# A change to a kernel

A Trainium2 kernel in Tile. Each change is traced through the code before it is run; then its result is given, and at the end why.

## The inputs

From the reference program:

~~~python
kernel_name = 'mk_adj_preln_d4_adj_64_70db6f'
~~~

The reference program's inputs, by name, type and shape:

~~~text
x: float32 [4096, 64]
adj: float32 [4096, 4096]
L0_gnn_intent_embeds: float32 [4096, 32]
L0_gnn_W_sp: float32 [6, 64, 32]
L0_gnn_a_sp: float32 [6, 64]
L0_gnn_W_int: float32 [2, 64, 32]
L0_gnn_a_int: float32 [2, 64]
L0_gnn_W_out: float32 [256, 64]
L0_gnn_a_out: float32 [128]
L1_gnn_r: float32 [1]
L1_gnn_w_att: float32 [128, 1]
L1_gnn_b_att: float32 [1]
L2_gnn_W: float32 [128, 64]
L2_gnn_b: float32 [64]
L3_gnn_weight: float32 [64, 64]
L3_gnn_bias: float32 [64]
~~~

## The kernel

This version passes the check below. Parts that the changes do not touch are left out, as marked.

~~~python
import math
from itertools import zip_longest
from contextlib import ExitStack, contextmanager
import concourse.bass as bass
import concourse.tile as tile
from concourse import bass_isa, mybir
from concourse.masks import make_identity
from concourse._compat import with_exitstack
F32 = mybir.dt.float32
BF16 = mybir.dt.bfloat16
F16 = mybir.dt.float16
F8 = mybir.dt.float8e4
I32 = mybir.dt.int32
# ... lines 14 to 19 left out
PSUM = bass.MemoryType.PSUM
DRAM = bass.MemoryType.DRAM
RMAX = bass_isa.ReduceOp.max
P = 128
N = 4096
NB = N // P
D = 64
G = 512
NG = N // G
GB = G // P
JT = 4
NQ = NB // JT
ALPHA = 0.2
LN_EPS = 1e-5
# ... lines 34 to 41 left out
ONE_EXP = float(1 << 23)
LMAX = 400.0
DIST_S = float(1 << 13)
A_MAX = float(D)
DIST_K = 0.55
DIST_B = 3.0
DIST_MAX = 0.75
F_SQ = -0.03703006834951923
# ... lines 50 to 57 stand in the diff
SHIFT_Z = 40.0
VAL = float(1 << 14)
LO = float(1 << 11)
# ... lines 61 to 64 left out
def general_kernel(
    ctx: ExitStack,
# ... lines 67 to 84 left out
):
    nc = tc.nc
    NH, F, O = W_sp.shape[0] + W_int.shape[0], W_sp.shape[1], W_sp.shape[2]
    HS = W_sp.shape[0]
    HI = W_int.shape[0]
    DI = intentT.shape[0]
# ... lines 91 to 93 left out
    D1 = D + 1
    cpool = ctx.enter_context(tc.tile_pool(name="const", bufs=1))
    npool = ctx.enter_context(tc.tile_pool(name="nodes", bufs=1))
    spool = ctx.enter_context(tc.tile_pool(name="small", bufs=2))
# ... lines 98 to 106 left out
    eps_t = const(LN_EPS, "eps_t")
# ... lines 108 to 125 left out
    def layernorm_relu():
        with tc.tile_pool(name="ln", bufs=1) as wide:
            layernorm_relu_in(wide)
    def layernorm_relu_in(wide):
# ... lines 130 to 135 left out
        var = small("ln_var")
        nc.vector.tensor_reduce(var, sq, AX.X, ALU.add)
        nc.scalar.activation(var, var, AF.Sqrt, bias=eps_t, scale=1.0 / D)
# ... lines 139 to 142 left out
        ps = pool.tile([P, G], F32, name="tr", tag="misc")
# ... lines 144 to 147 left out
        ps = pool.tile([P, G], F32, name="row", tag="misc")
# ... lines 149 to 156 left out
        st = pool.tile([width, G], F32, name="sums", tag="sums", bufs=2)
        nc.scalar.copy(st, acc)
        ps = ps_pool.tile([P, GB, width], F32, name="sumsT", tag="misc")
# ... lines 160 to 212 left out
        nc.scalar.activation(dst, t, AF.Exp, scale=1.0 - ALPHA)
    with ExitStack() as l0:
# ... lines 215 to 235 left out
        with ExitStack() as ha:
            hp = ha.enter_context(tc.tile_pool(name="heads", bufs=1))
            work = ha.enter_context(tc.tile_pool(name="hwork", bufs=2))
            ps_acc = ha.enter_context(tc.tile_pool(name="ps_acc", bufs=6, space=PSUM))
# ... lines 240 to 293 left out
            f2 = hp.tile([P, NB, NH], F32, name="f2")
# ... lines 295 to 319 left out
            for g in range(NG):
# ... lines 321 to 331 left out
                accs = [
# ... lines 333 to 350 left out
                for b in range(GB):
                    pt = ps.tile([P, NH // 2, P], F32, name="pairsT", tag="misc")
# ... lines 353 to 388 left out
        with ExitStack() as oa:
            hp = oa.enter_context(tc.tile_pool(name="outatt", bufs=1))
            work = oa.enter_context(tc.tile_pool(name="owork", bufs=2))
            ps_acc = oa.enter_context(tc.tile_pool(name="ps_oacc", bufs=2, space=PSUM))
# ... lines 393 to 422 left out
    with ExitStack() as l1:
        lp = l1.enter_context(tc.tile_pool(name="l1", bufs=1))
        wide = l1.enter_context(tc.tile_pool(name="l1wide", bufs=2))
        work = l1.enter_context(tc.tile_pool(name="l1work", bufs=3))
        ps_acc = l1.enter_context(tc.tile_pool(name="ps_vacc", bufs=2, space=PSUM))
        ps_dist = l1.enter_context(tc.tile_pool(name="ps_dist", bufs=2, space=PSUM))
        ps = l1.enter_context(tc.tile_pool(name="ps_l1", bufs=2, space=PSUM))
# ... lines 430 to 478 left out
        nc.scalar.activation(la, zn, AF.Ln, bias=one_t, scale=1.0)
# ... lines 480 to 483 left out
        left = dot(h, wab[:, 0:1, :].to_broadcast([P, NB, D]), "left")
# ... lines 485 to 488 left out
        XQ = lp.tile([P, NB, D1], F32, name="XQ")
# ... lines 490 to 494 left out
        for dst, scale, fill in (
            (XA, 1.0, lambda t: (nc.vector.memset(t[:, :, D], 1.0),
                                 nc.vector.tensor_copy(t[:, :, D + 1], a))),
            (LDn, m2c, lambda t: (nc.vector.memset(t[:, :, D], 1.0),
                                  nc.vector.tensor_scalar(t[:, :, D + 1], a, c2, None, ALU.mult))),
            (LDs, -2.0, lambda t: (nc.vector.tensor_copy(t[:, :, D], a),
# ... lines 501 to 513 left out
        VQ = lp.tile([P, NB, D1], F32, name="VQ")
# ... lines 515 to 580 left out
        un = norm_of(dot(u, u, "uu"), "un")
        nc.vector.tensor_scalar(un, un, sqc, None, ALU.mult)
        arg = small("arg")
# ... lines 584 to 611 left out
    with ExitStack() as l2:
        lp = l2.enter_context(tc.tile_pool(name="l2", bufs=1))
        work = l2.enter_context(tc.tile_pool(name="l2work", bufs=2))
        ps_acc = l2.enter_context(tc.tile_pool(name="ps_nacc", bufs=2, space=PSUM))
        ps = l2.enter_context(tc.tile_pool(name="ps_l2", bufs=3, space=PSUM))
# ... lines 617 to 664 left out
    with ExitStack() as l3:
        lp = l3.enter_context(tc.tile_pool(name="l3", bufs=1))
        work = l3.enter_context(tc.tile_pool(name="l3work", bufs=3))
        ps_acc = l3.enter_context(tc.tile_pool(name="ps_sacc", bufs=2, space=PSUM))
        ps = l3.enter_context(tc.tile_pool(name="ps_l3", bufs=2, space=PSUM))
# ... lines 670 to 684 left out
        after = lp.tile([P, P], BF16, name="after")
# ... lines 686 to 702 left out
        for g in range(NG):
            acc = ps_acc.tile([D, G], F32, name="sacc", tag="sacc")
            later = None
            for q in reversed(range(NQ)):
# ... lines 707 to 709 left out
                for t in reversed(range(JT)):
# ... lines 711 to 717 left out
                    if j > 0:
                        now = work.tile([P, G], BF16, name="later", tag="later")
# ... lines 720 to 723 left out
                        later = now
# ... lines 725 to 769 left out
):
    nc = tc.nc
    NH, F, O = W_sp.shape[0] + W_int.shape[0], W_sp.shape[1], W_sp.shape[2]
    HS = W_sp.shape[0]
    HI = W_int.shape[0]
    DI = intentT.shape[0]
# ... lines 776 to 778 left out
    D1 = D + 1
    fpool = top.enter_context(tc.tile_pool(name="flag", bufs=1))
    again = fpool.tile([P, 1], I32, name="again")
    ctx = ExitStack()
    cpool = ctx.enter_context(tc.tile_pool(name="const", bufs=1))
    npool = ctx.enter_context(tc.tile_pool(name="nodes", bufs=1))
    spool = ctx.enter_context(tc.tile_pool(name="small", bufs=2))
# ... lines 786 to 792 left out
    def const(value, name):
        t = consts[:, len(const_names) : len(const_names) + 1]
        const_names.append(name)
        nc.vector.memset(t, value)
        return t
    eps_t = const(LN_EPS, "eps_t")
# ... lines 799 to 804 left out
    x = npool.tile([P, NB, D], F32, name="x")
    halves = [slice(b, b + NB // 2) for b in range(0, NB, NB // 2)]
    def load_x(form="(b p) f -> p b f"):
        for bs in halves:
# ... lines 809 to 815 stand in the diff
            t,
            adjT[q * JT * P : (q + 1) * JT * P, g * G : (g + 1) * G].rearrange(
# ... lines 818 to 822 left out
    def in_order():
# ... lines 824 to 826 left out
        start = next(k for k in reversed(range(len(traced))) if traced[k] is mark) + 1
# ... lines 828 to 840 left out
    def over(col, width):
        return col.unsqueeze(2).to_broadcast([P, col.shape[1], width])
    def load_rows(pool, c):
        raw = pool.tile([P, HW], F32, name="raw", tag="raw", bufs=2)
        nc.sync.dma_start(raw, adjT[c % NB * P : (c % NB + 1) * P, c // NB * HW : (c // NB + 1) * HW])
        return raw
    def check_rows(raw, at):
        nc.vector.scalar_tensor_tensor(
            raw, raw, 0.0, raw, ALU.is_gt, ALU.not_equal, accum_out=bad[:, at : at + 1]
# ... lines 850 to 859 stand in the diff
        nc.vector.tensor_reduce(mean, x[:, bs], AX.X, ALU.add)
        yield False
        nc.vector.tensor_scalar(mean, mean, 1.0 / D, None, ALU.mult)
        nc.vector.tensor_tensor(hb, x[:, bs], over(mean, D), ALU.subtract)
        yield False
        sq = wide.tile([P, nb, D], F32, name="ln_sq", tag=tag)
        if act:
            nc.scalar.activation(sq, hb, AF.Square)
        else:
            nc.vector.tensor_tensor(sq, hb, hb, ALU.mult)
# ... lines 870 to 878 stand in the diff
        with ExitStack() as ln:
            wide = pool or ln.enter_context(tc.tile_pool(name="ln", bufs=2))
            for bs in halves:
                for _ in norm_steps(bs, wide, tag, act=pool is None):
                    pass
    def transpose_to(dst, src, cols, pool, engine_copy):
        ps = pool.tile([P, G], F32, name="tr", tag="misc")
        for b, s in enumerate(src):
            nc.tensor.transpose(ps[:cols, b * P : (b + 1) * P], s, ident)
        engine_copy(dst, ps[:cols, : len(src) * P])
    def row_of(cols, pool):
        ps = pool.tile([P, G], F32, name="row", tag="misc")
# ... lines 891 to 897 left out
    def by_node(acc, width, pool, ps_pool):
        st = pool.tile([width, G], F32, name="sums", tag="sums", bufs=2)
        nc.scalar.copy(st, acc)
        ps = ps_pool.tile([P, GB, width], F32, name="sumsT", tag="misc")
# ... lines 902 to 914 left out
    with ExitStack() as l0:
# ... lines 916 to 1007 left out
        later = [[(mask_d[q][1].bitcast(F8), edges_of(q, 1))] for q in range(NQ)]
# ... lines 1009 to 1029 left out
        def staggered(*streams):
            live, left = [], list(streams)
# ... lines 1032 to 1092 left out
        def value_part(hd, yb, yc, bs, src, s, pz):
            nc.vector.tensor_tensor(pz, src, over(fz[:, s, bs, hd], O), ALU.mult)
            yield 1
            if s == 0 and hd >= HS:
                parts = [yb[:, c, bs] for c in range(3)]
# ... lines 1098 to 1117 left out
        def factor_parts(i, fs):
            nc.vector.tensor_scalar(fs, fz[:, i], VAL, None, ALU.mult)
            yield 1
            parts = [fd[:, :, :, 3 * i + c] for c in range(3)]
# ... lines 1122 to 1126 left out
        with ExitStack() as pa:
            hp = pa.enter_context(tc.tile_pool(name="prep", bufs=1))
# ... lines 1129 to 1165 left out
            rows = spool.tile([P, 1], F32, name="rows")
# ... lines 1167 to 1172 left out
            now = value_tiles()
# ... lines 1174 to 1261 left out
        with ExitStack() as ha:
            hp = ha.enter_context(tc.tile_pool(name="heads", bufs=2))
# ... lines 1264 to 1266 left out
            ps_acc = ha.enter_context(tc.tile_pool(name="ps_acc", bufs=1, space=PSUM))
# ... lines 1268 to 1291 left out
            for hf in range(2):
# ... lines 1293 to 1301 left out
                for hd in range(NH):
# ... lines 1303 to 1321 left out
                    if hf == 0 and hd + 1 < NH:
# ... lines 1323 to 1325 left out
                        now = value_tiles()
                        coming = value_steps(hd + 1, *now, zt, free[2])
                    elif hf == 0 or hd + 1 < NH:
                        now = value_tiles()
# ... lines 1330 to 1340 left out
                    parts = [(accB, yb[:, c]) for c in range(3)]
                    if spatial:
                        parts = [(a, yb[:, c].bitcast(F16)) for c, a in enumerate((accB, accL))]
# ... lines 1344 to 1445 left out
                        pf = ps.tile([P, GB, NS, NH], F32, name="pf", tag="misc")
# ... lines 1447 to 1481 left out
                    def finish_unit(hf=hf, hd=hd, ev=ev, fme=fme):
# ... lines 1483 to 1487 left out
                            pt = ps.tile([P, GB, NS, O], F32, name="pt", tag="misc")
# ... lines 1489 to 1507 left out
                        pt = by_block(2)
# ... lines 1509 to 1555 left out
        lq = ctx.enter_context(tc.tile_pool(name="l1", bufs=1))
# ... lines 1557 to 1583 left out
        a, pc, pm, pinv, pabs, left, nrb = (
            lq.tile([P, NB], F32, name=n) for n in ("a", "pc", "pm", "pinv", "pabs", "left", "nrb")
        )
        XQ = who[:, :, 0:D1]
        XA_all, LD_all = (lq.tile([P, N], F32, name=n) for n in ("XAf", "LDf"))
# ... lines 1589 to 1598 left out
        def layer1_nodes(bs, work, aug):
            n = bs.stop - bs.start
            yield from norm_steps(bs, work, "fat")
            hb = h[:, bs]
            def fat(name):
                return work.tile([P, n, D], F32, name=name, tag="fat")
# ... lines 1605 to 1669 left out
        def layer1_sides(bs, ps, aug):
            for b0 in range(bs.start, bs.stop, OB):
                sides = (XC, C_XL, P), (LC, C_XH, P), (XH, C_XH2, KA), (LH, C_XH3, KA)
                for i, (dst, c, cols) in enumerate(sides):
                    pt = ps.tile([P, OB * P], F16, name="trd", tag="misc")
# ... lines 1675 to 1681 left out
        def layer1_scores(work, ps):
            parts = work.tile([P, 3, NB], F32, name="parts", bufs=1)
# ... lines 1684 to 1692 left out
            pt = ps.tile([3 * NB, P], F32, name="ppt", tag="misc")
            nc.tensor.transpose(pt, parts.rearrange("p c b -> p (c b)"), ident)
            rows = work.tile([3 * NB, P], BF16, name="prows", bufs=1)
# ... lines 1696 to 1700 left out
        NK = HO2 // G
        OB = HO2 // P
        with ExitStack() as ob:
            hp = ob.enter_context(tc.tile_pool(name="outatt", bufs=1))
            work = ob.enter_context(tc.tile_pool(name="owork", bufs=2))
            ps_acc = ob.enter_context(tc.tile_pool(name="ps_oacc", bufs=6, space=PSUM))
# ... lines 1707 to 1745 left out
            with in_order():
# ... lines 1747 to 1768 left out
                def parts(g, i):
# ... lines 1770 to 1827 left out
            def finish_unit(u, evs):
# ... lines 1829 to 1849 left out
                for k in range(NK):
# ... lines 1851 to 1867 left out
                    b0 = u * OB + k * GB
# ... lines 1869 to 1871 left out
            for u in range(4):
                us = slice(u * HO2, (u + 1) * HO2)
                hs = slice((u % 2) * HO2, (u % 2 + 1) * HO2)
# ... lines 1875 to 1879 left out
                for q in range(NQ):
# ... lines 1881 to 1888 left out
                    for t in range(0, JT, 2):
# ... lines 1890 to 1901 left out
                        for acc, Y, E in products:
                            for i in range(2):
                                for k in range(NK):
                                    sums = nc.tensor.matmul(
# ... lines 1906 to 1929 left out
                    if q == 0 and pending:
                        finish_unit(*pending)
                        beside = layer1_nodes(slice((u - 1) * OB, u * OB), work, aug)
# ... lines 1933 to 1946 left out
                for k in range(NK):
# ... lines 1948 to 1956 left out
                    evs.append(ev)
                pending = (u, evs)
            with behind(sums.ins):
                layer1_sides(slice(0, NB - OB), ps, aug)
            finish_unit(*pending)
            for _ in layer1_nodes(slice(NB - OB, NB), work, aug):
                pass
            layer1_sides(slice(NB - OB, NB), ps, aug)
# ... lines 1965 to 1974 left out
    nc.vector.scalar_tensor_tensor(tmp, left, -1.0, left, ALU.mult, ALU.max)
# ... lines 1976 to 1990 left out
    nc.vector.tensor_scalar(w2_, wall[:, 4:5], LMAX, None, ALU.is_gt)
    nc.vector.tensor_tensor(w1, w1, w2_, ALU.add)
# ... lines 1993 to 1999 stand in the diff
        nc.vector.tensor_scalar(rb, nrb, -1.0, None, ALU.mult)
        noid = fp.tile([P, P], BF16, name="noid")
# ... lines 2002 to 2004 left out
            nc.gpsimd.memset(one3[r : r + 3, :], 1.0)
        work = es.enter_context(tc.tile_pool(name="pfwork", bufs=2))
# ... lines 2007 to 2013 stand in the diff
            ps_l = ss.enter_context(tc.tile_pool(name="ps_l", bufs=2, space=PSUM))
            ps_f = ss.enter_context(tc.tile_pool(name="ps_f", bufs=2, space=PSUM))
            ps_a = ss.enter_context(tc.tile_pool(name="ps_a", bufs=1, space=PSUM))
            def ways(gi, gj):
                return [(gj, gi)] if gi == gj else [(gj, gi), (gi, gj)]
            def load_edges(gi, gj):
                for src, tgt in ways(gi, gj):
# ... lines 2021 to 2025 left out
            def score_pair(src, tgt, b0):
                if b0 == 0:
# ... lines 2028 to 2030 left out
                for b in range(b0, b0 + 2):
# ... lines 2032 to 2035 left out
                    pls.append(pl)
                for k, pl in enumerate(pls):
                    rs = slice(k * O, (k + 1) * O)
                    nc.tensor.matmul(
                        pl, lhsT=one3[rs], rhs=MOV[rs, grp(tgt)], start=False, stop=True
                    )
                for k, pl in enumerate(pls):
                    j = src * GB + b0 + k
                    nc.scalar.activation(
                        sg[:, b0 + k, :], pl, AF.Sigmoid, bias=rb[:, j : j + 1], scale=1.0
                    )
            def distance(gi, gj, b):
                if b == 0:
                    far[gi, gj] = work.tile([P, GB, G], F32, name="yt", tag="yt", bufs=3)
                js = slice((gj * GB + b) * P, (gj * GB + b + 1) * P)
# ... lines 2051 to 2053 left out
                nc.scalar.activation(
# ... lines 2055 to 2057 left out
                    bias=nb_t,
# ... lines 2059 to 2078 left out
            def turn(gi, gj, t0):
                F_, v = far[gi, gj], sig[gi, gj]
                for t in range(t0, t0 + 2):
                    pf = ps_f.tile([P, G], F32, name="pf", tag="pf")
# ... lines 2083 to 2086 left out
                    nc.vector.scalar_tensor_tensor(
                        v[:, t, :], pf, F_K3, v[:, t, :], ALU.add, ALU.mult
                    )
            def add_up(acc, low, row, src, w, start, stop):
                cols, r, n = (slice(0, D), low, D) if row is None else (slice(D1 - 32, D1), row, 32)
                nc.tensor.matmul(
                    acc[r : r + n, :], lhsT=XQ[:, src, cols], rhs=w, start=start, stop=stop
                )
            def sums(gi, gj, t0):
                if t0 == 0:
                    if gj == 0:
                        accs[gi] = ps_a.tile([P, G], F32, name="acci", tag="acci")
                    accs["j"] = ps_a.tile([P, G], F32, name="accj", tag="accj")
                acci, accj, w = accs[gi], accs["j"], sig[gj, gi]
                if gi == gj:
                    j = gj * GB + t0
                    last = t0 + 2 == GB
                    add_up(accj, 0, None, j, w[:, t0], t0 == 0, last)
                    add_up(acci, D, None, j + 1, w[:, t0 + 1], gi == 0 and t0 == 0, last)
                    return
                v = sig[gi, gj]
                for c in range(t0, t0 + 2):
                    add_up(accj, 0, None, gi * GB + c, v[:, c], c == 0, c == GB - 1)
                    add_up(acci, D, None, gj * GB + c, w[:, c], gj == 0 and c == 0, False)
            def last_column(gi, gj, t0):
                acci, accj, w = accs[gi], accs["j"], sig[gj, gi]
                if gi == gj:
                    for b in range(GB) if t0 else ():
                        j = gj * GB + b
                        r = b // 2 * 32
                        if b % 2:
                            add_up(acci, 0, r, j, w[:, b], gi == 0, True)
                        else:
                            add_up(accj, 0, D + r, j, w[:, b], True, True)
                    return
                v = sig[gi, gj]
                for k in range(2):
                    c = t0 + k
# ... lines 2125 to 2142 stand in the diff
            with in_order():
                for n in range(-2, len(jobs) + 1):
                    done, now, soon, later = (job(n + k) for k in range(-1, 3))
                    if later and n + 2 > 0:
                        load_edges(*later)
                    for s in range(4):
# ... lines 2149 to 2153 left out
                        if s % 2 == 0 and now and now[0] != now[1]:
                            turn(*now, s)
                        if s % 2 and now:
                            sums(*now, s - 1)
                        if s == 2 and now:
                            last_column(*now, 0)
                        if later:
# ... lines 2161 to 2175 stand in the diff
            return wide.tile([P, n], F32, name=name, tag=name)
# ... lines 2177 to 2183 stand in the diff
                    pt[:, b, :], lhsT=VT[:, c : c + P], rhs=fold_v, start=True, stop=True
                )
            gs = slice(g * GB, (g + 1) * GB)
            nc.vector.tensor_tensor(VQ[:, gs, :], pt, over(pabs[:, gs], D1), ALU.mult)
            yield False
        t = fat("xv")
# ... lines 2190 to 2195 left out
        nc.vector.scalar_tensor_tensor(g, xu, m2c, VQ[:, bs, D], ALU.mult, ALU.add)
        nc.vector.tensor_tensor(g, g, pinv[:, bs], ALU.mult)
        t = fat("xg")
        nc.vector.tensor_tensor(t, hb, over(g, D), ALU.mult)
        yield False
        nc.vector.tensor_tensor(V, V, t, ALU.subtract)
        t = fat("vv")
# ... lines 2203 to 2205 left out
        nc.vector.tensor_tensor(xu, xu, g, ALU.subtract)
        nc.vector.tensor_tensor(xu, xu, f[:, bs], ALU.mult)
        uu, un, arg = scal("uu"), scal("un"), scal("arg")
# ... lines 2209 to 2219 stand in the diff
        nc.vector.tensor_tensor(uu, uu, arg, ALU.mult)
        nc.vector.tensor_tensor(xu, xu, arg, ALU.mult)
        num, den, one2, pp = scal("mnum"), scal("mden"), scal("one2"), scal("pp")
        nc.vector.tensor_scalar(one2, xu, p2c, 1.0, ALU.mult, ALU.add)
        nc.vector.tensor_tensor(den, ac2[:, bs], uu, ALU.mult)
        nc.vector.tensor_tensor(den, den, one2, ALU.add)
        nc.vector.tensor_scalar(den, den, MIN_NORM, None, ALU.max)
        nc.vector.scalar_tensor_tensor(pp, xu, 2.0, ab, ALU.mult, ALU.add)
# ... lines 2228 to 2239 stand in the diff
        nc.vector.tensor_tensor(V, V, over(arg, D), ALU.mult)
        yield False
        t = fat("xn")
        nc.vector.tensor_tensor(t, hb, over(num, D), ALU.mult)
        yield False
        nc.vector.tensor_tensor(V, V, t, ALU.add)
# ... lines 2246 to 2257 stand in the diff
        nc.vector.tensor_reduce(qsel, ids, AX.X, ALU.add)
        bsel = cp.tile([P, NB], F32, name="bsel")
        nc.vector.tensor_reduce(bsel, ids.rearrange("p q c -> p c q"), AX.X, ALU.add)
        fold_h = cp.tile([P, D], F32, name="fold_h")
        nc.vector.scalar_tensor_tensor(
            fold_h, ident[:, D:], 1.0 / LO, ident[:, 0:D], ALU.mult, ALU.add
        )
        cnt16 = cp.tile([P, G], BF16, name="cnt16")
        ps = es.enter_context(tc.tile_pool(name="ps_l23", bufs=2, space=PSUM))
        lp = es.enter_context(tc.tile_pool(name="l2f", bufs=1))
        work = es.enter_context(tc.tile_pool(name="l2fwork", bufs=2))
# ... lines 2269 to 2274 left out
        for i, unit in enumerate((1.0 / VALH, 1.0 / (LO * VALH))):
            half = w2e[i * D : (i + 1) * D, :]
            nc.gpsimd.dma_start(half, W2[D : 2 * D, :])
            nc.gpsimd.tensor_scalar(half, half, unit, None, ALU.mult)
        w3 = lp.tile([D, D], F32, name="w3f")
        nc.gpsimd.dma_start(w3, W3)
        b3t = lp.tile([P, D], F32, name="b3f")
        nc.gpsimd.dma_start(b3t, b3.unsqueeze(0).to_broadcast([P, D]))
# ... lines 2283 to 2292 stand in the diff
            in_=ones,
            pattern=[[-1, P]],
            compare_op=ALU.is_gt,
            fill=0.0,
# ... lines 2297 to 2321 stand in the diff
            return tc.issue_after(ready[-1].ins)
        with not_before_nodes():
            lat = lp.tile([P, P], BF16, name="lat")
            nc.vector.memset(lat, 0.0)
            for q in range(4):
                qs = slice(q * O, (q + 1) * O)
                nc.vector.tensor_copy(lat[qs, qs], aft[qs, qs])
            lat_all = lp.tile([P, O], BF16, name="lat_all")
            for q in range(4):
                qs = slice(q * O, (q + 1) * O)
# ... lines 2332 to 2341 left out
            pm3 = ps.tile([P, D], F32, name="pm3", tag="misc")
# ... lines 2343 to 2345 left out
            nc.scalar.activation(M3, M3, AF.Sqrt, scale=1.03 * D)
            nc.vector.tensor_scalar(M3, M3, 1e-30, None, ALU.max)
            Q3 = lp.tile([P, 1], F32, name="Q3")
            nc.vector.reciprocal(Q3, M3)
            nc.vector.tensor_scalar(w3, w3, Q3[0:D], VAL, ALU.mult, ALU.mult)
            fold_3 = lp.tile([P, D], F32, name="fold_3f")
            nc.vector.tensor_scalar(fold_3, fold_h, M3, 2.0**27 / VAL, ALU.mult, ALU.mult)
# ... lines 2353 to 2359 stand in the diff
                D,
                ps,
                nc.scalar.copy,
            )
        def layer2_group(b0, part, deg):
            bs = slice(b0, b0 + GB)
            pz = ps.tile([P, GB, 2 * D], F32, name="pz", tag="misc")
            for b in range(GB):
                c = (b0 + b) * P
# ... lines 2369 to 2389 left out
            nc.scalar.activation(nrm, nrm, AF.Sqrt)
            yield
            nc.vector.reciprocal(nrm, nrm)
# ... lines 2393 to 2396 left out
            for wait in norm_steps(bs, work, "sq2"):
                if wait:
                    yield
            hT = work.tile([D, G], F32, name="hT3", tag="hT3")
            transpose_to(hT, [h[:, b, :] for b in range(b0, b0 + GB)], D, ps, nc.scalar.copy)
            yield
            pu = ps.tile([P, GB, D], F32, name="psup", tag="misc")
# ... lines 2404 to 2407 left out
            nc.scalar.copy(SS[:, bs, 0, :], pu)
            yield
            lo = work.tile([P, GB, D], F32, name="lo3", tag="lo3")
            nc.vector.tensor_tensor(lo, pu, SS[:, bs, 0, :], ALU.subtract)
            nc.scalar.activation(SS[:, bs, 1, :], lo, AF.Copy, scale=LO)
            nc.gpsimd.tensor_tensor(xg, xg, b3t.unsqueeze(1).to_broadcast([P, GB, D]), ALU.add)
        def rows_of_edges(width):
            m = work.tile([P, JT * HW], U8, name="m2", tag="m2", bufs=3)
            return m.rearrange("p (t i) -> p t i", i=width)
        def in_turn(one, other):
# ... lines 2418 to 2425 stand in the diff
                nc.vector.tensor_scalar(late_x[lo, hf], pl[hi], VBITS, None, ALU.min)
# ... lines 2427 to 2433 stand in the diff
                for t in range(JT):
                    j = q * JT + t
                    for k in range(NS):
                        nc.tensor.matmul(
# ... lines 2438 to 2445 stand in the diff
                    for k in range(NS):
                        nc.tensor.matmul(
# ... lines 2448 to 2455 stand in the diff
            nc.gpsimd.tensor_copy(cnt16, cf)
            ev = [work.tile([P, G], F32, name="ev2", tag="ev2", bufs=NS) for _ in range(NS)]
            for k in range(NS):
                (nc.vector.tensor_copy if k % 2 else nc.scalar.copy)(ev[k], accs[k])
            pl = ps.tile([P, G], F32, name="plate", tag="misc")
            nc.tensor.matmul(pl, lhsT=lat, rhs=cnt16, start=True, stop=True)
            rank_rows(pl, 0)
            pd = ps.tile([P, GB, NS], F32, name="pdeg", tag="misc")
# ... lines 2464 to 2469 left out
            nc.vector.reciprocal(deg, deg)
            in_turn_all(*(layer2_group(g * GB, ev[g], deg[:, g, :]) for g in range(NS)))
            pl = ps_acc.tile([P, G], F32, name="plate1", tag="nacc")
            def segment(k):
                acc, dc = (ps_acc.tile([P, G], F32, name=n, tag="nacc") for n in ("nacc", "dc"))
                m8 = [rows_of_edges(G).bitcast(F8) for _ in range(2)]
                for q in range(NQ):
# ... lines 2477 to 2481 left out
                for j in range(NB):
                    nc.tensor.matmul(
                        acc,
                        lhsT=HH[:, j].rearrange("p s d -> p (s d)"),
# ... lines 2486 to 2507 left out
                pd = ps.tile([P, GB], F32, name="pdeg1", tag="misc")
# ... lines 2509 to 2517 left out
                nc.vector.tensor_scalar(deg, pd, 1.0, 1.0, ALU.add, ALU.max)
                nc.vector.reciprocal(deg, deg)
# ... lines 2520 to 2531 stand in the diff
            pvs = {ik: ps_v.tile([P, G], F32, name="pv", tag="pv") for ik in both[:-1]}
            pool, tag = (ps, "misc") if u else (ps_v, "pv")
# ... lines 2534 to 2552 left out
        def clamp(pvs, most):
            w = work.tile([P, 2, HO2], I16, name="w3b", tag="w3b")
            for i, k in both:
                wk = w[:, i, k * G : (k + 1) * G]
                if k or most and i:
# ... lines 2558 to 2561 left out
        def add_up(u, j0, w):
            if j0 == 0:
                accs[u] = [ps_acc.tile([P, G], F32, name="sacc", tag="sacc") for _ in range(NK)]
            for i, j in enumerate(range(j0, j0 + 2)):
# ... lines 2566 to 2576 left out
            for k, acc in enumerate(accs.pop(u)):
                (nc.vector.tensor_copy if k else nc.scalar.copy)(ev[:, k, :], acc)
            return u, ev
        def bring(u, ev):
            for k in range(NK):
                b0 = (u * NK + k) * GB
                pn = ps.tile([P, GB, D], F32, name="pn3", tag="misc")
# ... lines 2584 to 2592 left out
                nc.vector.tensor_tensor(og, pn, x[:, b0 : b0 + GB, :], ALU.add)
                nc.sync.dma_start(
                    out[b0 * P : (b0 + GB) * P, :].rearrange("(b p) f -> p b f", p=P), og
                )
        with in_order():
            for n in range(4 * PAIRS):
                u, j0 = n // PAIRS, n % PAIRS * 2
                if j0 % (2 * JT) == 0:
                    q, at = j0 // JT, u % 2 * HO2
                    edges = rows_of_edges(HO2)
                    for i in range(2):
                        nc.sync.dma_start(
                            edges[:, i * JT : (i + 1) * JT],
# ... lines 2606 to 2628 stand in the diff
            wide = es.enter_context(tc.tile_pool(name="finwide", bufs=2))
            VT = vp.tile([P, N], F32, name="VT")
            fold_v = vp.tile([P, D1], F32, name="fold_v")
            nc.vector.tensor_copy(fold_v[:, 0:D], ident[:, 0:D])
# ... lines 2633 to 2640 stand in the diff
            )
            nc.vector.tensor_scalar(f, pm, hrow, None, ALU.mult)
            nc.vector.tensor_tensor(f, f, pc, ALU.mult)
            nc.vector.tensor_tensor(f2, f, f, ALU.mult)
            nc.vector.tensor_tensor(pf, f, pc, ALU.mult)
# ... lines 2646 to 2652 stand in the diff
    ctx.close()
    general = nc.values_load(again[0:1, 0:1], min_val=0, max_val=1)
    with tc.If(general == 1):
# ... lines 2656 to 2682 left out
def kernel(**inputs):
# ... lines 2684 to 2686 left out
    from concourse import mybir as _mybir
    from concourse.bass_utils import run_bass_kernel_spmd as _run
    nc = _bacc.Bacc("TRN2", target_bir_lowering=False, num_devices=1)
    arrays, args = {}, []
    for name in _INS:
# ... lines 2692 to 2694 left out
        args.append(nc.dram_tensor(f"in_{name}_dram", a.shape, _mybir.dt.from_np(a.dtype), kind="ExternalInput").ap())
    for i, (shape, dtype) in enumerate(_OUTS):
        dt = _mybir.dt.from_np(_np.dtype(dtype))
        args.append(nc.dram_tensor(f"out_{i}_dram", shape, dt, kind="ExternalOutput").ap())
# ... lines 2699 to 2703 left out
~~~

## The check

Each version is built for the chip and then run in the instruction-level simulator with its race detector on. The run must end, and the outputs must be finite and agree with the reference within bounds. A version can fail by a data race, a semaphore race, a deadlock, NaN or inf, wrong values, a read of memory that it has not written, or a refusal by the build. The simulator fills memory that was never written with NaN and refuses most reads of bytes that still belong to an earlier tile. Tile gives a tile its slot at its first write; tiles of one tag take their slots in the order in which the code first writes them, while other ready work may be reordered; a deadlock over slots is found when the kernel is built. The race detector takes semaphore waits and drains, with what follows from them, as order. Queue order serves between TensorE's matmuls and transposes, except in the row-tile case below; on another engine it does not order a compute instruction's write after an earlier compute instruction's read, whatever the distance. It also counts as data races, when nothing orders them, two engines on one PSUM bank and 32-partition quadrant, reads included; two matmuls from different row tiles of one tiling mode into one bank and quadrant; and two Pool instructions in which different Q7 cores both read or both write the same 16 partitions, the cores being counted from each operand's start partition. A wait on an engine's compute instruction covers its earlier compute instructions. Most reads of SBUF or PSUM bytes last written under another tensor's name are refused, padding included.

## Change 1, to the kernel above

~~~diff
--- before.py
+++ after.py
@@ -50,8 +50,11 @@
 F_K1 = 0.010207503250773534
 F_K3 = 0.00035329103868535786
 F_C = 1186.920286584489
+ROOT_BITS = float(0x5F3759DF)
 HW = N // 2
 NS = HW // G
+QB = NB // 4
+CHECKS_3 = 29
 HB = NB // 2
 EDGE = 56.0
 EDGES4 = 0x38383838
@@ -809,7 +812,7 @@
             nc.sync.dma_start(x[:, bs], x_in.rearrange(form, p=P)[:, bs])
     load_x("(p b) f -> p b f")
     h = npool.tile([P, NB, D], F32, name="h")
-    bad = npool.tile([P, 2 * NB + 2 + NB // 2], F32, name="bad")
+    bad = npool.tile([P, 2 * NB + 2 + CHECKS_3], F32, name="bad")
     def load_adj(apool, g, q):
         t = apool.tile([P, JT, G], F32, name="adj", tag="adj")
         nc.sync.dma_start(
@@ -850,10 +853,21 @@
         )
     def count_odd(pool, c):
         check_rows(load_rows(pool, c), c)
-    todo = iter(range(2 * NB))
+    todo = list(range(2 * NB))
     def small(name, width=NB):
         return spool.tile([P, width], F32, name=name, tag=name)
-    def norm_steps(bs, wide, tag, act=True):
+    def inverse_root(name, v, pool):
+        y, t = (pool.tile([P, v.shape[1]], F32, name=n, tag=n) for n in (name, name + "t"))
+        nc.vector.tensor_scalar(
+            y.bitcast(I32), v.bitcast(I32), -0.5, ROOT_BITS, ALU.mult, ALU.add
+        )
+        for _ in range(3):
+            nc.gpsimd.tensor_tensor(t, y, y, ALU.mult)
+            nc.gpsimd.tensor_tensor(t, t, v, ALU.mult)
+            nc.gpsimd.tensor_scalar(t, t, -0.5, 1.5, ALU.mult, ALU.add)
+            nc.gpsimd.tensor_tensor(y, y, t, ALU.mult)
+        return y
+    def norm_steps(bs, wide, tag, act=True, beside=False):
         nb = bs.stop - bs.start
         hb = h[:, bs]
         mean = small("ln_mean", NB // 2)[:, 0:nb]
@@ -870,9 +884,15 @@
         yield act
         var = small("ln_var", NB // 2)[:, 0:nb]
         nc.vector.tensor_reduce(var, sq, AX.X, ALU.add)
-        nc.scalar.activation(var, var, AF.Sqrt, bias=eps_t, scale=1.0 / D)
-        yield True
-        nc.vector.reciprocal(var, var)
+        if beside:
+            nc.gpsimd.tensor_scalar(var, var, 1.0 / D, LN_EPS, ALU.mult, ALU.add)
+            yield True
+            var = inverse_root("ln_root", var, wide)
+            yield True
+        else:
+            nc.scalar.activation(var, var, AF.Sqrt, bias=eps_t, scale=1.0 / D)
+            yield True
+            nc.vector.reciprocal(var, var)
         nc.vector.scalar_tensor_tensor(hb, hb, 0.0, over(var, D), ALU.max, ALU.mult)
         yield False
     def layernorm_relu(pool=None, tag="wide"):
@@ -1993,7 +2013,7 @@
     nc.vector.tensor_scalar(w1, w1, 0.0, None, ALU.is_gt)
     nc.vector.tensor_copy(again, w1)
     general = nc.values_load(again[0:1, 0:1], min_val=0, max_val=1)
-    def pairs_fast(es, VT):
+    def pairs_fast(es, VT, nodes):
         fp = es.enter_context(tc.tile_pool(name="pf", bufs=1))
         one3 = fp.tile([P, P], BF16, name="one3")
         rb = fp.tile([P, NB], F32, name="rb")
@@ -2007,7 +2027,8 @@
         nc.scalar.preload_act_table_set("sigmoid_and_others")
         def grp(g):
             return slice(g * G, (g + 1) * G)
-        jobs = [(gi, gj) for gi in range(NG) for gj in range(gi + 1)]
+        jobs = [(gi, gj) for gi in reversed(range(NG)) for gj in range(gi + 1)]
+        ends = []
         edges, sig, far, accs, squares = {}, {}, {}, {}, {}
         with ExitStack() as ss:
             ps_u = ss.enter_context(tc.tile_pool(name="ps_u", bufs=2, space=PSUM))
@@ -2125,18 +2146,29 @@
                     add_up(accj, 0, D + k * 32, gi * GB + c, v[:, c], t0 == 0, t0 > 0)
                     add_up(acci, 0, k * 32, gj * GB + c, w[:, c], gj == 0 and t0 == 0, False)
             def bring(gi, gj):
+                accj = accs.pop("j")
+                if gi == NG - 1:
+                    nc.vector.tensor_copy(VT[:, grp(gj)], accj)
+                else:
+                    nc.vector.tensor_tensor(VT[:, grp(gj)], VT[:, grp(gj)], accj, ALU.add)
                 if gi == gj:
                     acci = accs.pop(gi)
-                    nc.vector.tensor_copy(VT[0:D, grp(gi)], acci[D : 2 * D])
-                    nc.vector.tensor_copy(VT[D : 2 * D, grp(gi)], acci[0:D])
-                nc.vector.tensor_tensor(VT[:, grp(gj)], VT[:, grp(gj)], accs.pop("j"), ALU.add)
+                    for to, r in ((0, D), (D, 0)):
+                        half = VT[to : to + D, grp(gi)]
+                        nc.vector.tensor_tensor(half, half, acci[r : r + D], ALU.add)
+                    if gi % 2 == 0 and gi:
+                        ends.append(nodes(gi * GB, lambda: ps_f.tile([P, G], F32, name="pf", tag="pf")))
                 del far[gi, gj]
                 for way in ways(gi, gj):
                     del sig[way], edges[way]
             def check_edges():
-                c = next(todo, None)
-                if c is not None:
-                    count_odd(work, c)
+                count_odd(work, todo.pop(0))
+            def end_nodes(most):
+                while ends and most:
+                    wait = next(ends[0], None)
+                    if wait is None:
+                        ends.pop(0)
+                    most = 0 if wait else most - 1
             def job(n):
                 return jobs[n] if 0 <= n < len(jobs) else None
             load_edges(*jobs[0])
@@ -2161,15 +2193,18 @@
                             distance(*later, s)
                             if s % 2:
                                 square(*later, s - 1)
+                        busy = bool(ends)
+                        end_nodes(1 if later else 2)
                         if s == 1 and soon:
                             factor(*soon)
-                        if n >= 0 and (s == 2 or s == 0 and (not now or now[0] == now[1])):
+                        if n >= 0 and not busy and (s == 2 or s == 0 and (not now or now[0] == now[1])):
                             check_edges()
                         if s == 3 and soon:
                             weigh(*soon)
                             for _ in range(2 if n < 0 else 0):
                                 check_edges()
-    def finish_steps(bs, VQ, VT, fold_v, pabs, f, f2, kp, pf, ac2, wide, ps):
+        return ends
+    def finish_steps(bs, VQ, VT, fold_v, pabs, f, f2, kp, pf, ac2, wide, bank, beside):
         n = bs.stop - bs.start
         V, hb, ab = VQ[:, bs, 0:D], h[:, bs], a[:, bs]
         def scal(name):
@@ -2177,7 +2212,7 @@
         def fat(name):
             return wide.tile([P, n, D], F32, name=name, tag="fat")
         for g in range(bs.start // GB, bs.stop // GB):
-            pt = ps.tile([P, GB, D1], F32, name="pvt", tag="misc")
+            pt = bank()[:, 0 : GB * D1].rearrange("p (b d) -> p b d", d=D1)
             for b in range(GB):
                 c = (g * GB + b) * P
                 nc.tensor.matmul(
@@ -2209,11 +2244,19 @@
         nc.vector.tensor_reduce(uu, t, AX.X, ALU.add)
         nc.vector.tensor_tensor(uu, uu, f2[:, bs], ALU.mult)
         nc.vector.tensor_scalar(un, uu, MIN_NORM, None, ALU.max)
-        nc.scalar.activation(un, un, AF.Sqrt)
-        yield True
-        nc.vector.tensor_tensor(arg, un, kp[:, bs], ALU.mult)
-        nc.scalar.activation(arg, arg, AF.Tanh)
-        nc.vector.reciprocal(un, un)
+        if beside:
+            yield False
+            norm, un = un, inverse_root("un_root", un, wide)
+            nc.gpsimd.tensor_tensor(norm, norm, un, ALU.mult)
+            nc.gpsimd.tensor_tensor(arg, norm, kp[:, bs], ALU.mult)
+            yield True
+            nc.scalar.activation(arg, arg, AF.Tanh)
+        else:
+            nc.scalar.activation(un, un, AF.Sqrt)
+            yield True
+            nc.vector.tensor_tensor(arg, un, kp[:, bs], ALU.mult)
+            nc.scalar.activation(arg, arg, AF.Tanh)
+            nc.vector.reciprocal(un, un)
         yield True
         nc.vector.scalar_tensor_tensor(arg, un, rabs, arg, ALU.mult, ALU.mult)
         nc.vector.tensor_tensor(uu, uu, arg, ALU.mult)
@@ -2228,12 +2271,17 @@
         nc.vector.tensor_tensor(pp, pp, uu, ALU.add)
         nc.vector.tensor_tensor(pp, pp, den, ALU.mult)
         nc.vector.tensor_scalar(pp, pp, 1e-36, None, ALU.max)
-        nc.scalar.activation(pp, pp, AF.Sqrt)
+        if beside:
+            yield False
+            pp = inverse_root("pp_root", pp, wide)
+        else:
+            nc.scalar.activation(pp, pp, AF.Sqrt)
         nc.vector.scalar_tensor_tensor(num, uu, cc, one2, ALU.mult, ALU.add)
         nc.vector.reciprocal(den, den)
         nc.vector.tensor_tensor(arg, arg, pf[:, bs], ALU.mult)
         yield True
-        nc.vector.reciprocal(pp, pp)
+        if not beside:
+            nc.vector.reciprocal(pp, pp)
         nc.vector.scalar_tensor_tensor(den, pp, maxn, den, ALU.mult, ALU.min)
         nc.vector.tensor_tensor(arg, arg, den, ALU.mult)
         nc.vector.tensor_tensor(num, num, den, ALU.mult)
@@ -2246,12 +2294,13 @@
         yield False
         nc.vector.tensor_tensor(x[:, bs], x[:, bs], V, ALU.add)
         yield False
-        yield from norm_steps(bs, wide, "fat")
+        yield from norm_steps(bs, wide, "fat", beside=beside)
     VALH = float(1 << 12)
     VBITS = 128.0
-    def layers_fast(es, wide, *sums):
+    def layers_fast(es, wide, nodes, ends, parts, ready):
         HO2 = N // 4
         NK = HO2 // G
+        HH, SS = parts
         cp = es.enter_context(tc.tile_pool(name="lconst", bufs=1))
         ids = ident.rearrange("p (q c) -> p q c", q=4)
         qsel = cp.tile([P, 4], F32, name="qsel")
@@ -2283,10 +2332,6 @@
         sel = lp.tile([P, NB * O], BF16, name="sel")
         nc.gpsimd.memset(sel, 0.0)
         nc.gpsimd.memset(sel[:, :: O + 1], 1.0)
-        HH, SS = (
-            t.rearrange("p (b s d) -> p b s d", s=2, d=D)
-            for t in (XA_all.bitcast(F16)[:, 0:N], XA_all.bitcast(F16)[:, N:])
-        )
         aft = lp.tile([P, P], F32, name="aftf")
         nc.gpsimd.affine_select(
             out=aft,
@@ -2297,25 +2342,12 @@
             base=0,
             channel_multiplier=1,
         )
-        ready = []
-        QB = NB // 4
-        def nodes(bs):
-            yield from finish_steps(bs, *sums, wide, ps)
-            hs = wide.tile([P, QB, D], F32, name="hs", tag="fat")
-            nc.scalar.activation(HH[:, bs, 0, :], h[:, bs], AF.Copy, scale=VALH)
-            yield True
-            ready.append(
-                nc.vector.scalar_tensor_tensor(
-                    hs, h[:, bs], VALH, HH[:, bs, 0, :], ALU.mult, ALU.subtract
-                )
-            )
-            nc.scalar.activation(HH[:, bs, 1, :], hs, AF.Copy, scale=LO)
-        quarters = [nodes(slice(b, b + QB)) for b in range(0, NB, QB)]
+        ends.append(nodes(0, lambda: ps.tile([P, G], F32, name="pvt", tag="misc"), False))
         with in_order():
-            for quarter, after in zip(quarters, quarters[1:] + [iter(())]):
-                most = 7
+            for quarter, after in zip(ends, ends[1:] + [iter(())]):
+                most = 12
                 for wait in quarter:
-                    for _ in range(min(2, most) if wait else 0):
+                    for _ in range(min(3, most) if wait else 0):
                         next(after, None)
                         most -= 1
         def not_before_nodes():
@@ -2353,7 +2385,7 @@
         late, late_x = (lp.tile([P, 2, G], BF16, name=n) for n in ("late", "late_x"))
         hT2 = lp.tile([D + 1, N], F32, name="hT2")
         nc.gpsimd.memset(hT2[D : D + 1, :], 1.0)
-        for b0 in range(0, NB, GB):
+        for b0 in reversed(range(0, NB, GB)):
             transpose_to(
                 hT2[0:D, b0 * P : (b0 + GB) * P],
                 [h[:, b, :] for b in range(b0, b0 + GB)],
@@ -2418,8 +2450,13 @@
             for _ in zip_longest(one, other):
                 pass
         def in_turn_all(*groups):
-            for pair in zip(groups[::2], groups[1::2]):
+            for n, pair in enumerate(zip(groups[::2], groups[1::2])):
                 in_turn(*pair)
+                some_checks(3 - n)
+        def some_checks(left):
+            n = len(todo) - CHECKS_3
+            for _ in range(-(-n // left)):
+                count_odd(work, todo.pop(0))
         def rank_rows(pl, hf):
             nc.vector.tensor_scalar(late[:, hf], pl, VBITS, None, ALU.min)
             for lo, hi in ((slice(0, D), slice(D, P)), (slice(D, P), slice(0, D))):
@@ -2427,7 +2464,7 @@
         with tc.tile_pool(name="ps_nacc", bufs=6, space=PSUM) as ps_acc:
             accs = [ps_acc.tile([P, G], F32, name="nacc", tag="nacc") for _ in range(NS)]
             dc = ps_acc.tile([P, G], F32, name="dc", tag="nacc")
-            for q in range(NQ):
+            for n, q in enumerate(reversed(range(NQ))):
                 m = rows_of_edges(HW)
                 nc.sync.dma_start(m, mask_d[q][0])
                 m8 = m.bitcast(F8)
@@ -2438,8 +2475,8 @@
                             accs[k],
                             lhsT=HH[:, j].rearrange("p s d -> p (s d)"),
                             rhs=m8[:, t, k * G : (k + 1) * G],
-                            start=(j == 0),
-                            stop=(j == NB - 1),
+                            start=(n == 0 and t == 0),
+                            stop=(n == NQ - 1 and t == JT - 1),
                         )
                 for t in range(JT):
                     j = q * JT + t
@@ -2448,8 +2485,8 @@
                             dc[k * O : (k + 1) * O, :],
                             lhsT=sel[:, j * O : (j + 1) * O],
                             rhs=m8[:, t, k * G : (k + 1) * G],
-                            start=(j == 0),
-                            stop=(j == NB - 1),
+                            start=(n == 0 and t == 0),
+                            stop=(n == NQ - 1 and t == JT - 1),
                         )
             cf = work.tile([P, G], F32, name="cf", tag="cf")
             nc.vector.tensor_copy(cf, dc)
@@ -2520,12 +2557,15 @@
                 return layer2_group(HB + k * GB, ev, deg)
             for k in range(0, NS, 2):
                 in_turn(segment(k), segment(k + 1))
+                some_checks(1)
+            assert len(todo) == CHECKS_3
             rank_rows(pl, 1)
         ps_acc = es.enter_context(tc.tile_pool(name="ps_sacc", bufs=2, space=PSUM))
         ps_v = es.enter_context(tc.tile_pool(name="ps_v", bufs=4, space=PSUM))
         PAIRS = NB // 2
-        c = next(todo)
+        c = todo.pop(0)
         rows = load_rows(work, c)
+        halves_done = 0
         edges, accs, last, ready = None, {}, None, None
         both = [(i, k) for i in range(2) for k in range(NK)]
         def ranks(u, j0):
@@ -2606,23 +2646,25 @@
                             mask_d[q + i][u // 2][:, :, at : at + HO2],
                         )
                 pvs = ranks(u, j0)
-                checks = u and (n - PAIRS) % 3
+                checks = n >= 4 * PAIRS - 2 * CHECKS_3
                 w = clamp(pvs, checks)
                 if checks:
-                    if checks == 1:
-                        check_rows(rows[:, 0 : HW // 2], c)
-                    else:
-                        check_rows(rows[:, HW // 2 :], 2 * NB + 2 + (n - PAIRS) // 3)
-                        c = next(todo, None)
-                        if c is not None:
-                            rows = load_rows(work, c)
+                    i, odd = divmod(halves_done, 2)
+                    check_rows(
+                        rows[:, odd * (HW // 2) : (odd + 1) * (HW // 2)],
+                        2 * NB + 2 + i if odd else c,
+                    )
+                    halves_done += 1
+                    if odd and todo:
+                        c = todo.pop(0)
+                        rows = load_rows(work, c)
                 done = add_up(*last) if last else None
                 if ready:
                     bring(*ready)
                 ready, last = done, (u, j0, w)
             nc.vector.tensor_reduce(bad[:, 0:1], bad, AX.X, ALU.add)
             bring(*add_up(*last))
-        assert next(todo, None) is None
+        assert not todo
     with tc.If(general == 0):
         with ExitStack() as es:
             vp = es.enter_context(tc.tile_pool(name="vq", bufs=1))
@@ -2633,8 +2675,6 @@
             nc.vector.tensor_tensor(
                 fold_v[:, D:], ident[:, D + 31 : D + 32], ident[:, P - 1 :], ALU.add
             )
-            with ExitStack() as pe:
-                pairs_fast(pe, VT)
             nc.vector.tensor_scalar(pabs, pabs, sqc, 2.0 * F_C, ALU.mult, ALU.mult)
             f, f2, kp, pf, ac2 = (
                 vp.tile([P, NB], F32, name=n) for n in ("finf", "finf2", "kp", "finpf", "ac2")
@@ -2646,7 +2686,28 @@
             nc.vector.reciprocal(kp, pm)
             nc.vector.tensor_scalar(kp, kp, sqc, None, ALU.mult)
             nc.vector.tensor_scalar(ac2, a, c2, None, ALU.mult)
-            layers_fast(es, wide, XQ, VT, fold_v, pabs, f, f2, kp, pf, ac2)
+            HH, SS = (
+                t.rearrange("p (b s d) -> p b s d", s=2, d=D)
+                for t in (XA_all.bitcast(F16)[:, 0:N], XA_all.bitcast(F16)[:, N:])
+            )
+            ready = []
+            def nodes(b0, bank, beside=True):
+                bs = slice(b0, b0 + QB)
+                yield from finish_steps(
+                    bs, XQ, VT, fold_v, pabs, f, f2, kp, pf, ac2, wide, bank, beside
+                )
+                hs = wide.tile([P, QB, D], F32, name="hs", tag="fat")
+                nc.scalar.activation(HH[:, bs, 0, :], h[:, bs], AF.Copy, scale=VALH)
+                yield True
+                ready.append(
+                    nc.vector.scalar_tensor_tensor(
+                        hs, h[:, bs], VALH, HH[:, bs, 0, :], ALU.mult, ALU.subtract
+                    )
+                )
+                nc.scalar.activation(HH[:, bs, 1, :], hs, AF.Copy, scale=LO)
+            with ExitStack() as pe:
+                ends = pairs_fast(pe, VT, nodes)
+            layers_fast(es, wide, nodes, ends, (HH, SS), ready)
         odd = spool.tile([P, 1], F32, name="odd")
         nc.gpsimd.partition_all_reduce(odd, bad[:, 0:1], P, RMAX)
         nc.vector.tensor_scalar(again, odd, 0.0, None, ALU.is_gt)
~~~

### Trace

1. The hunks in order.
- Constants: `ROOT_BITS`, `QB = 8`, `CHECKS_3 = 29`.
- `bad` grows from 82 to 95 columns.
- `todo` becomes a list; `inverse_root` is new (DVE seed, Pool Newton steps); `norm_steps` gains `beside`.
- `pairs_fast` takes `nodes`, runs `gi` from 7 down to 0, changes how VT is first written, and interleaves `end_nodes` using `ps_f` banks (tag "pf").
- `finish_steps` takes `bank` and `beside`.
- `layers_fast` receives HH, SS, `ends` and `ready`; its node interleave becomes 3 per wait, at most 12.
- Layer 2 loops `q` in reverse with new start/stop flags; `some_checks` is added.
- Layer 3 checks run for the last 58 trips.
- The caller moves the `pabs`, `f`, `kp` block ahead of `pairs_fast`.

2. VT: is it written before it is read? The first row is gi=7, gj=0..7, and `bring` does `tensor_copy(VT[:, grp(gj)], accj)`, which fills all eight groups over all 128 partitions. At (7,7) the copy precedes `half + acci[r : r + D]`. Later rows add. Group 6 collects accj of (7,6) and (6,6), and acci of 6; group 3 collects accj of (7,3)..(3,3), then acci of 3. At (0,0), accj and acci finish group 0. The sum is complete and each first write is a copy.

3. Operands of that add: output and `half` share an SBUF start (0 or 64); the other input is PSUM at the opposite half. There is one PSUM tensor input and one SBUF input, so the two-SBUF quadrant rule does not apply. By the Trainium skill's PSUM page, VectorE may take one tensor input from PSUM.

4. Accumulators: does the reversed order break the start flags? `accs[gi]` is created at `gj == 0`, and gj still ascends within gi. `gi == 0 and t0 == 0` on the diagonal serves (0,0), still the only job of its row. After (7,7) comes (6,0), the same diagonal-to-first-column transition as before. (1,1) followed by (0,0) is new, but `bring` pops acci of 1 as `done`; its exact line in the loop is left out, and that loop order is unchanged.

5. HH overwrites XA_all while pairs still run: is a needed operand lost? Block b of HH occupies f16 columns b*128..b*128+127. The generator for gi=6 covers blocks 24..31, groups 6 and 7; jobs left have gi, gj <= 5. XQ is rewritten for the same blocks, and `add_up` reads `XQ[:, src]` only with src < 24 by then. The lines that cut XC and XH out of XA_all are left out. `layer1_sides` fills sides per node block, which fits a node-column layout, and a write after a read is ordered by Tile's tracking. No printed line shows a later reader.

6. Banks: `bank()[:, 0 : GB * D1]` uses 260 of 512 fp32, one bank. `pf` has two slots; `turn` allocates and consumes inside one call, and a node step fills and reads its bank before `yield False`. Could a leftover generator call `ps_f.tile` after `ss` closes? The jobs of row 2 are 30..32, so (2,2) is brought at n=33. The row-4 generator starts at n=26 (jobs 21..25). Up to n=33 it gets about 32 steps, then at most two per s for n=34..36. Visible yields number about 19, so row 2's first two steps (its banks) fall inside the loop. The last quarter uses layers' own `ps`.

7. Counting checks: does `assert len(todo) == CHECKS_3` hold? Without `busy`: n=-1 gives 2, n=0..35 give 36 at s=2, eight diagonals at s=0, n=36 gives 2; total 48 of 64. At most 35 may be taken here. Each generator takes at least 20 steps with its exhaustion, or five n at four per n. Row 6 removes about n=15..19 (5). Row 4 removes n=26..30 (5) and the diagonal (3,3) at n=29. Row 2 removes about three n plus (1,1) at n=34. So about 33 are consumed; the hidden yields only lower that. With, say, 25 taken, 39 remain: 10 spare, `some_checks(3)` takes 4, `some_checks(2)` takes 3, `some_checks(1)` takes 3, leaving 29; the second call with left 1 takes none.

8. Layer 3: after `c = todo.pop(0)`, 28 remain. `checks` holds for n=6..63, 58 trips, 29 pairs. Columns run 2*NB+2+0 .. 2*NB+2+28, that is 66..94 of 95. The last odd trip finds `todo` empty and skips the pop, then `assert not todo` holds. Every new column is written before the final reduce.

9. `inverse_root`: the int32 view times -0.5 plus 0x5F3759DF stays positive and below 2^31. fp32 rounding costs low bits only, and three Newton steps recover them. With v >= 1e-36, y*y is near 1e36, finite, and times v near 1. In `finish_steps`, `norm*un` yields the root and `un` the reciprocal, as later lines expect; `pp` becomes the reciprocal, and its old `reciprocal` is skipped under `if not beside`. Pool operands are SBUF tiles starting at partition 0, so each core stays on its own partitions.

10. Slots for "fat", bufs 2: each generator holds one fat tile across a yield, and only `quarter` and `after` are interleaved, so two held tiles meet two slots. Running `after` three steps only recycles its own released tile. The root tiles are one per tag per generator, also within two. Row generators in the pairs loop run serially from `ends[0]`. This closes provided slots come from the free pool, as Tile does it.

11. Layer 2: `start=(n == 0 and t == 0)` with q=7 first is the first matmul of each k; stop falls at q=0, t=3. The dc groups write 32-partition column tiles, each its own quadrant, so one k's start does not clear another's bits. `not_before_nodes` uses `ready[-1]` before the later `ready = None`; the list is shared with `nodes`, so it is filled.

12. The moved block: `pabs` is scaled before `pairs_fast`, and f, kp, pf and ac2 are written before the first generator reads them. Printed pair code reads `rb` from `nrb`, not `pabs`; parts of `factor` and `weigh` are left out. Space growth is 52 bytes of `bad` plus about 384 bytes of roots, small.

13. Weighing: no printed line yields a fault. The riskiest new access is the HH write into XA_all during the pair loop; the reversed `jobs` list closes it, since later jobs touch only lower groups. The left-out layout and the check count leave moderate doubt. The forecast is that the check is passed.

Verdict before the run: it passes the check (chance of passing: 77 in 100).

### Result

The version passed the check.

## Why change 1 passed

A near version read memory that it had not written, or went out of bounds:

~~~text
RuntimeError: Attempt to read data for sbuf tensor bad_89 (id: 12) accessed memory that's partially uninitialized
~~~

From that version to this one:

~~~diff
--- before.py
+++ after.py
@@ -55,4 +55,5 @@
 NS = HW // G
 QB = NB // 4
+CHECKS_3 = 29
 HB = NB // 2
 EDGE = 56.0
@@ -812,5 +813,5 @@
     load_x("(p b) f -> p b f")
     h = npool.tile([P, NB, D], F32, name="h")
-    bad = npool.tile([P, 3 * NB + 2], F32, name="bad")
+    bad = npool.tile([P, 2 * NB + 2 + CHECKS_3], F32, name="bad")
     def load_adj(apool, g, q):
         t = apool.tile([P, JT, G], F32, name="adj", tag="adj")
@@ -2297,5 +2298,4 @@
     VALH = float(1 << 12)
     VBITS = 128.0
-    CHECKS_3 = 29
     def layers_fast(es, wide, nodes, ends, parts, ready):
         HO2 = N // 4
~~~

The easiest place to break was the width of `bad`. The closing `nc.vector.tensor_reduce(bad[:, 0:1], bad, AX.X, ALU.add)` reads every column, so every column needs a writer.

With NB = 32, `bad` now has 64 + 2 + 29 = 95 columns. Whole-row checks write at `c`, below 64. The late checks write `2 * NB + 2 + i if odd else c`. They run for n = 6 to 63, which is 58 trips or 29 pairs, so `i` goes from 0 to 28 and the columns from 66 to 94. The writers of columns 64 and 65 stand in left-out lines.

The near version allocated `3 * NB + 2`, which is 98 columns, with the same 29 pairs. Columns 95, 96 and 97 then had no writer. Its message calls a read of `bad_89` "partially uninitialized"; the only printed line that reads those columns is that reduce. Moving `CHECKS_3` to the top lets the allocation use it.

The deciding rule comes from the message and the check: a `tensor_reduce` that reads SBUF bytes never written is refused. `assert len(todo) == CHECKS_3` and `assert not todo` keep the number of rows checked late equal to the `CHECKS_3` columns added for their second halves.

The trace in hindsight. The forecast was right. Step 8 decided it: 58 trips, 29 pairs, columns 66 to 94 of 95, each written before the reduce. That is exactly what the near version broke, although the last step named the HH write as the riskiest access instead.

One count in step 7 is short. Row 2's generator starts at n=33 and needs at least 20 steps, so `busy` still holds at n=35 and also skips the diagonal (0,0) there; by the visible yields it lasts into n=36 and skips those two checks too. That gives at most about 30 checks taken rather than 33, which only strengthens the step's bound of 35.

Step 5 rested on a guess about the layout of XC and XH in left-out lines. Step 7's "about 33" depends on hidden yields and on the unprinted place of `bring`. Step 9 took "v >= 1e-36" for all roots, while `MIN_NORM` is not printed. The pass settles these for the simulator on the tested inputs: the build assertion held, no needed operand was lost, and the roots stayed accurate enough. Chip behaviour was not run.

To carry over. When a change alters how many columns of a shared flag tile the checks write, count the written columns against the allocated width, because a reduce over the whole tile reads any spare column as unwritten memory.
